# Two relational graph layers and a sheaf layer over 400,000 edges

A Trainium2 kernel in raw Bass, and a series of changes to it. Each change is traced through the code, then its result is given.

The kernel processes 400,000 edges in 125 groups of 3,200, held as 25 columns on 128 partitions, for two relational layers and then a sheaf layer. In the sorted sheaf path, SP loads a window of node rows per group, Pool gathers the source rows, PE and ACT run the hidden layer in seven `QUADS`, and DVE forms the messages. PE then sums messages with one-hot matmuls: `acc` builds the destination sums in `ps_accw`, and `back` builds the source sums in the two `ps_sum` buffers, which DVE adds into SBUF accumulators. PE runs one group ahead, so `turn(g)` issues `rounds` for group g + 1, with `acc(g)` inside it, and then `back(g)`. Every ordering between engines is a counted semaphore, with seeds such as `dve.sem_inc(sh["drained"], 2 * NQ)` for the first groups.

## The inputs

The reference program's inputs, by name, type and shape:

~~~text
x: float32 [12500, 16]
src: int32 [400000]
dst: int32 [400000]
edge_type_8: int32 [400000]
L0_gnn_W1: float32 [8, 16, 16]
L0_gnn_root1: float32 [16, 16]
L0_gnn_b1: float32 [16]
L0_gnn_W2: float32 [8, 16, 16]
L0_gnn_root2: float32 [16, 16]
L0_gnn_b2: float32 [16]
L1_gnn_W1: float32 [64, 32]
L1_gnn_b1: float32 [64]
L1_gnn_W2: float32 [16, 64]
L1_gnn_b2: float32 [16]
~~~

## The kernel

This version passes the check below. Parts that the changes do not touch are left out, as marked.

~~~python
import numpy as np
import concourse.bass as bass
from concourse import mybir
from contextlib import ExitStack
P = 128
N, D, R, E = 12500, 16, 8, 400000
TG = 25
GE = P * TG
NG = E // GE
UNITS = [(0, 13), (13, 25)]
UMAX = 13
W = 128
NB = -(-N // P)
NP = NB * P
NW = NP // W
NACC = NP + W
CB = 7
CN = CB * P
NC = NB // CB
HID = 64
ROW = D + 1
XS = 2 * D
XY = XS + D
XROW = XY + 3 * D // 2
NT = 5
TROWS = NP + P
CHUNKS = [[(0, 4), (4, 8), (8, 12), (12, 13)], [(0, 4), (4, 8), (8, 12)]]
NCH = sum(len(c) for c in CHUNKS)
SPAN = 7
NBS = NB + SPAN - 1
QUADS = [(j, min(j + 4, TG)) for j in range(0, TG, 4)]
NQ = len(QUADS)
VSPLIT = 16
PER_TABLE = [[len(range(k, b - a, NT)) for k in range(NT)] for a, b in UNITS]
T_GROUP = [sum(p[k] for p in PER_TABLE) for k in range(NT)]
GR = 500 // TG
ROWS = -(-NG // GR)
assert GE * NG == E and NC * CB == NB and NG % 2 == 1
class Chain:
    def __init__(self, eng, sem):
        self.eng, self.sem, self.n = eng, sem, 0
    def do(self, ins):
        ins.then_inc(self.sem, 1)
        self.n += 1
    def wait(self, but=0):
        if self.n > but:
            self.eng.wait_ge(self.sem, self.n - but)
    def restart(self):
        if self.n:
            self.wait()
            self.eng.sem_clear(self.sem)
            self.n = 0
def each_group(eng, body, last=NG):
    with eng.Fori(0, last // 2) as h:
        for b in range(2):
            body(h * 2 + b, b, h)
    if last % 2:
        body(last - 1, 0, last // 2)
def build(nc, x, src, dst, et, l0w1, l0r1, l0b1, l0w2, l0r2, l0b2, l1w1, l1b1, l1w2, l1b2, out):
    f32, i32, bf16 = mybir.dt.float32, mybir.dt.int32, mybir.dt.bfloat16
    ALU, ACT = mybir.AluOpType, mybir.ActivationFunctionType
    AX = mybir.AxisListType.X
    RMAX = bass.bass_isa.ReduceOp.max
    ctx = ExitStack()
    with ctx:
        def sb(name, shape, dt=f32):
            return ctx.enter_context(nc.sbuf_tensor(name, shape, dt))
        def sem(name):
            return ctx.enter_context(nc.semaphore(name))
        def sems(tag, names, pairs=""):
            s = {n: sem(f"{tag}_{n}") for n in names.split()}
            s.update({n: [sem(f"{tag}_{n}{k}") for k in range(2)] for n in pairs.split()})
            return s
        def carver(t):
            at = [0]
            def carve(*shape, dt=f32):
                size = int(np.prod(shape))
                words = size if dt != bf16 else -(-size // 2)
                v = t[:, at[0]:at[0] + words]
                at[0] += words
                assert at[0] <= t.shape[1], (at, t.shape)
                if dt != f32:
                    v = v.bitcast(dt)[:, 0:size]
                if len(shape) == 1:
                    return v
                names = "abcd"[:len(shape)]
                return v.rearrange(f"p ({' '.join(names)}) -> p {' '.join(names)}", **dict(zip(names, shape)))
            return carve
        h_table = nc.dram_tensor("h_table", [NP, D], f32).ap()
        x1_table = nc.dram_tensor("x1_table", [NP, XY], f32).ap()
        win_table = nc.dram_tensor("win_table", [TROWS, XROW], f32).ap()
        x1_plain = nc.dram_tensor("x1_plain", [NP, ROW], f32).ap()
        sums = [nc.dram_tensor(f"sums{k}", [TROWS, D], f32).ap() for k in range(NT)]
        block_table = nc.dram_tensor("block_table", [NG, 32], i32).ap()
        edges = sb("edges", [P, 3 * NG * TG])
        src_i, dst_i, typ_i = (edges[:, k * NG * TG:(k + 1) * NG * TG].bitcast(i32).rearrange("p (g j) -> p g j", j=TG)
                               for k in range(3))
        fields = edges[:, 0:2 * NG * TG].bitcast(bf16).rearrange("p (g j f) -> p g j f", j=TG, f=4)
        LO, BLK, DST, TYP = range(4)
        src_s = edges[:, 2 * NG * TG:3 * NG * TG].bitcast(i32).rearrange("p (g j) -> p g j", j=TG)
        agg = sb("agg", [P, NACC])
        big = sb("big", [P, NACC])
        cnt = big[0:R, :]
# ... lines 104 to 191 left out
        acc_odd = carve(NBS, D)
        rows = [xx_both[:, 0:TG * (XY + D)].rearrange("p (j f) -> p j f", f=XY + D), carve(TG, XY + D)]
        acc_w = carve(D)
        msg_rest = carve(TG, D)
# ... lines 196 to 200 left out
        f_qv = carve(TG)
        blk7 = [carve(TG, SPAN) for _ in range(2)]
        f_neg = carve(TG)
        xwin = [carve(XROW) for _ in range(2)]
        msg_part = carve(TG, 3, D, dt=bf16)
        bank = [ctx.enter_context(nc.psum_tensor(f"bank{k}", [P, 512], f32)) for k in range(8)]
        ps_acc, ps_cnt, ps_hist = bank[0], bank[1], bank[2]
        ps_rank, ps_tot, ps_fld = bank[3], bank[4], bank[5]
        ps_E = [bank[3], bank[4]]
        ps_xT = [bank[5], bank[6]]
        ps_o = bank[7]
        ps_t = [bank[1], bank[2]]
        ps_h = [bank[3], bank[4]]
        ps_v, ps_r, ps_s = bank[5], bank[6], bank[7]
        ps_dT, ps_rT, ps_hid, ps_vv, ps_y = bank[1], bank[2], bank[3], [bank[4], bank[5]], bank[6]
        ps_accw, ps_accT = bank[0][:, 0:D], bank[0][0:D, D:D + W]
        ps_sum = [bank[7], ps_hid]
        s_iota, s_consts, s_zeroed, s_loaded, s_dst, s_first, s_row = (
            sem(n) for n in "s_iota s_consts s_zeroed s_loaded s_dst s_first s_row".split())
        s_red, s_redall, s_flag, s_tick, s_vch, s_ach = (
            sem(n) for n in "s_red s_redall s_flag s_tick s_vch s_ach".split())
        s_orig = [sem(f"s_orig{k}") for k in range(2)]
        s_inv, s_E, s_aggc, s_xsc, s_xTp, s_xTc, s_node, s_hnode = (
            sem(n) for n in "s_inv s_E s_aggc s_xsc s_xTp s_xTc s_node s_hnode".split())
        s_nodes, s_htab, s_ztab, s_rows, s_xtab, s_exp, s_act, s_end, s_free, s_sums, s_out = (
            sem(n) for n in "s_nodes s_htab s_ztab s_rows s_xtab s_exp s_act s_end s_free s_sums s_out".split())
        gen = [sems(f"gen{k}", "idx hot acc hhot hist", "xfree gat") for k in range(2)]
        so = sems("sort", "idx part hot acc nlo lohot hist blkhot tot totc base nrl rlhot fld fldps fldc rows rowsps blk",
                  "es esfree xfree gat")
        fa = sems("rel2", "idx part hot acc", "xfree gat")
        gs = sems("sheafg", "idx hot acc tr xt hp hs vd vfree rr rused same msg sp ms idxo", "xfree gat scat")
        s_table = [sem(f"s_table{k}") for k in range(NT)]
        sh = sems("sheaf", "idx hot tr dt xd xdc ttr xt hp hs vd vfree neg srchot msg msgblk acc accc accT sc drained",
                  "xfree gat win winfree")
        NLOAD = 40
        block = ctx.enter_context(nc.Block())
        groups = "(g p j) -> p g j"
        def blocks(ap):
            return ap.rearrange("(b p) d -> p b d", p=P)
        @block.sync
        def _(sp):
            loads = []
            def load(o, i):
                sp.dma_start(o, i, allow_slow_non_contiguous=True).then_inc(s_loaded, 16)
                loads.append(1)
# ... lines 246 to 248 left out
            sp.wait_ge(s_zeroed, 1)
            load(x_node[:, 0:NB - 1, :], blocks(x[0:(NB - 1) * P, :]))
            load(x_node[0:N - (NB - 1) * P, NB - 1, :], x[(NB - 1) * P:N, :])
            for k, (w, r, b) in enumerate(((l0w1, l0r1, l0b1), (l0w2, l0r2, l0b2))):
                load(wrel[k][:, :], w.rearrange("r d f -> (r d) f"))
                load(root[k][0:D, :], r)
                load(root[k][D:ROW, :], b.rearrange("(o f) -> o f", o=1))
            w1T = l1w1.rearrange("h k -> k h")
            for half, (a, b) in enumerate(((0, ROW), (ROW, 0))):
                load(w_hid[a:a + D, half * HID:(half + 1) * HID], w1T[0:D, :])
                load(w_hid[b:b + D, half * HID:(half + 1) * HID], w1T[D:2 * D, :])
                for k in range(4):
                    for end, i in enumerate((half, 1 - half)):
                        load(w_four[end * 4 * D + k * D:end * 4 * D + (k + 1) * D, half * HID:(half + 1) * HID],
                             w1T[i * D:(i + 1) * D, :])
                load(b_hid[half * HID:(half + 1) * HID, :], l1b1.rearrange("(h o) -> h o", o=1))
                load(w_out[half * HID:(half + 1) * HID, half * D:(half + 1) * D], l1w2.rearrange("d h -> h d"))
                load(b_out[:, half * D:(half + 1) * D], l1b2.partition_broadcast(P))
            for k in range(NT):
                load(sums[k].rearrange("(p f) d -> p (f d)", p=P), agg[:, 0:TROWS * D // P])
            load(win_table[NP:TROWS, :], agg[:, 0:XROW])
            assert len(loads) == NLOAD, len(loads)
            def load_edges(n):
                for k, (o, i) in enumerate(((src_i, src), (dst_i, dst), (typ_i, et))):
                    sp.dma_start(o, i.rearrange(groups, p=P, j=TG)).then_inc(s_orig[n], 16)
            sp.wait_ge(s_flag, 1)
            fast = sp.value_load(flag_i[0:1, 0:1], min_val=0, max_val=1)
            with sp.If(fast == 1):
                by_group = [e.rearrange("(g p j) -> g p j", p=P, j=TG) for e in (src, dst, et)]
                def stream(g, b, h):
                    sp.wait_ge(so["esfree"][b], h + 1)
                    for k in range(3):
                        sp.dma_start(es[b][:, k, :], by_group[k][g, :, :]).then_inc(so["es"][b], 16)
                each_group(sp, stream)
                sp.wait_ge(so["rows"], 1)
                sp.dma_start(block_table[:, 0:TG], row_i.rearrange("p (g j) -> p g j", j=TG)).then_inc(so["blk"], 16)
            with sp.Else():
                load_edges(0)
            sp.wait_ge(s_hnode, NC)
            sp.dma_start(blocks(h_table), h_node).then_inc(s_htab, 16)
            sp.wait_ge(s_flag, 2)
            fast2 = sp.value_load(flag_i[0:1, 1:2], min_val=0, max_val=1)
            with sp.If(fast2 == 1):
                sp.sem_inc(s_tick, 1)
            with sp.Else():
                load_edges(1)
            sp.wait_ge(s_ztab, 1)
            with sp.If(fast2 == 1):
                sp.wait_ge(s_rows, 1)
                sp.dma_start(blocks(x1_table), node_rows[:, :, 0:XY]).then_inc(s_xtab, 16)
                sp.dma_start(blocks(win_table[0:NP, :]), node_rows).then_inc(s_xtab, 16)
                sp.wait_ge(s_xtab, 32)
                def window(g, b, h):
                    sp.wait_ge(sh["winfree"][b], h + 1)
                    base = sp.value_load(first_i[0:1, bass.ds(g, 1)], min_val=0, max_val=N - 1)
                    sp.dma_start(xwin[b], win_table[bass.ds(base, W), :]).then_inc(sh["win"][b], 16)
                each_group(sp, window)
            with sp.Else():
                sp.dma_start(blocks(x1_plain)[:, :, 0:D], x_node[:, :, :]).then_inc(s_xtab, 16)
                sp.dma_start(blocks(x1_plain)[:, :, D], deg[:, :], allow_slow_non_contiguous=True).then_inc(s_xtab, 16)
                sp.wait_ge(s_end, 1)
                sp.wait_ge(s_free, 1)
                for k in range(NT):
                    sp.dma_start(tab[k].rearrange("p (b d) -> p b d", d=D), blocks(sums[k][0:NP, :])).then_inc(s_sums, 16)
            sp.wait_ge(s_out, 1)
            sp.dma_start(blocks(out[0:(NB - 1) * P, :]), x_node[:, 0:NB - 1, :]).then_inc(s_out, 16)
            sp.dma_start(out[(NB - 1) * P:N, :], x_node[0:N - (NB - 1) * P, NB - 1, :]).then_inc(s_out, 16)
            sp.wait_ge(s_out, 33)
        LOADED = 16 * NLOAD
        @block.gpsimd
        def _(pool):
            def iota(t, pattern, base=0, mult=0):
                nc.gpsimd.iota(t, pattern, base=base, channel_multiplier=mult,
                               allow_small_or_imprecise_dtypes=True).then_inc(s_iota, 1)
            iota(ident[:, :], [[1, P]], mult=-1)
            iota(iota_w[:, :], [[1, P]])
            iota(iota_r[:, :], [[1, R]])
            iota(expand[:, :], [[1, P]], mult=-D)
            iota(dump[:, :], [[0, 1]], base=NP, mult=1)
            iota(base_tab[:, NG:NG + NW], [[W, NW]])
            iota(earlier[:, :, :], [[-1, TG], [1, TG]])
            def worst(n):
                pool.wait_ge(s_red, n)
                nc.gpsimd.partition_all_reduce(red_all[:, :], red[:, :], P, RMAX).then_inc(s_redall, 1)
# ... lines 333 to 335 left out
            def gather(to, table, at):
                return pool.indirect_dma_start(out=to, out_offset=None, in_=table,
                                               in_offset=bass.IndirectOffsetOnAxis(ap=at, axis=0))
            def rows_general(s, table):
                with pool.Fori(0, NG) as g:
                    for u, (a, b) in enumerate(UNITS):
                        pool.wait_ge(s["xfree"][u], g + 1)
                        pool.sem_inc(s_tick, 1)
                        nc.gpsimd.tensor_copy(idx[u][:, 0:b - a], src_i[:, g, a:b]).then_inc(s["idx"], 1)
                        pool.wait_ge(s["idx"], 2 * g + (u + 1))
                        pool.sem_inc(s_tick, 1)
                        for j in range(b - a):
                            gather(xx[u][:, j, 0:D], table, idx[u][:, j:j + 1]).then_inc(s["gat"][u], 16)
            def rows_by_group(s, table, cols, indices, to):
                def group(g, b, h):
                    pool.wait_ge(s["xfree"][b], h + 1)
                    pool.sem_inc(s_tick, 1)
                    if indices is None:
                        pool.wait_ge(s["es"][b], 48 * h + 48)
                        pool.sem_inc(s_tick, 1)
                    at = es[b][:, 0, :] if indices is None else indices[:, g, :]
                    nc.gpsimd.tensor_copy(idx[b][:, :], at).then_inc(s["idx"], 1)
                    pool.wait_ge(s["idx"], g + 1)
                    pool.sem_inc(s_tick, 1)
                    for j in range(TG):
                        gather(to[b][:, j, 0:cols], table, idx[b][:, j:j + 1]).then_inc(s["gat"][b], 16)
                each_group(pool, group)
            fast = pool.value_load(flag_i[0:1, 0:1], min_val=0, max_val=1)
            with pool.If(fast == 1):
                rows_by_group(so, x, D, None, xx)
                worst(2)
            with pool.Else():
                pool.wait_ge(s_orig[0], 48)
                rows_general(gen[0], x)
            pool.wait_ge(s_flag, 2)
            pool.wait_ge(s_htab, 16)
            fast2 = pool.value_load(flag_i[0:1, 1:2], min_val=0, max_val=1)
            with pool.If(fast2 == 1):
                rows_by_group(fa, h_table, D, src_s, xx)
                pool.wait_ge(s_xtab, 32)
                rows_by_group(sh, x1_table, XY, src_s, rows)
            with pool.Else():
                pool.wait_ge(s_orig[1], 48)
                rows_general(gen[1], h_table)
                pool.wait_ge(s_xtab, 32)
                def gather_unit(u, g):
                    a, b = UNITS[u]
                    pool.wait_ge(gs["xfree"][u], g + 1)
                    pool.sem_inc(s_tick, 1)
                    nc.gpsimd.tensor_copy(idx_s[u], src_i[:, g, a:a + b - a] if b - a == UMAX else src_i[:, g, a - 1:b]
                                          ).then_inc(gs["idx"], 1)
                    nc.gpsimd.tensor_copy(idx_d[u], dst_i[:, g, a:b] if b - a == UMAX else dst_i[:, g, a - 1:b]
                                          ).then_inc(gs["idx"], 1)
# ... lines 389 to 394 left out
                def scatter_unit(u, g):
# ... lines 396 to 400 left out
                    for j in range(b - a):
# ... lines 402 to 406 left out
                        pool.indirect_dma_start(out=sums[k], in_=msum[u][:, j, :], in_offset=None, compute_op=ALU.add,
                                                out_offset=bass.IndirectOffsetOnAxis(ap=idx_o[u][:, j:j + 1], axis=0)
                                                ).then_inc(s_table[k], 16)
                def scattered(u, g):
                    for k in range(NT):
                        done = PER_TABLE[0][k] + (PER_TABLE[1][k] if u else 0)
                        pool.wait_ge(s_table[k], 16 * T_GROUP[k] * g + 16 * done)
                    pool.sem_inc(gs["scat"][u], 1)
# ... lines 415 to 426 left out
        def _(dve):
            V = nc.vector
            ch = Chain(dve, s_vch)
            def in_parts(v, parts, rest):
                ch.do(V.tensor_copy(parts[0], v))
                ch.wait()
                ch.do(V.tensor_tensor(rest, v, parts[0], ALU.subtract))
                ch.wait()
                ch.do(V.tensor_copy(parts[1], rest))
                ch.wait()
                ch.do(V.tensor_tensor(parts[2], rest, parts[1], ALU.subtract))
            for t in (agg, big, x_node, w_hid, w_out, xT_c, ones, ones_b, deg):
                ch.do(V.memset(t[:], 1.0 if t in (ones, ones_b, xT_c) else 0.0))
            ch.wait()
# ... lines 441 to 452 left out
            ch.wait()
            ch.do(V.tensor_tensor(expand[:, :], expand[:, :], band, ALU.mult))
            ch.do(V.tensor_scalar(ident[:, :], ident[:, :], 0.0, None, ALU.is_equal))
            ch.wait()
            ch.do(V.tensor_copy(ident_b[:, :], ident[:, :]))
            ch.wait()
            for s in (gen[0], gen[1], so, fa, gs, sh):
                for t in s["xfree"]:
                    dve.sem_inc(t, 1)
            for s in (s_node, gs["vd"], gs["vfree"], gs["rused"], gs["ms"], *gs["scat"], *so["esfree"],
                      *sh["winfree"], sh["vfree"], sh["xdc"]):
                dve.sem_inc(s, 1)
            dve.sem_inc(sh["drained"], 2 * NQ)
            dve.sem_inc(s_consts, 1)
            dve.wait_ge(s_row, 1)
            ch.do(V.tensor_copy(base_tab[:, 0:NG], ps_acc[:, 0:NG]))
            dve.wait_ge(s_dst, 16)
            dve.wait_ge(s_loaded, LOADED)
            in_parts(w_four, w_part, w_rest)
            place, is_w3 = part_of[:, 0:1], part_of[:, 1:2]
            ch.do(V.tensor_scalar(place, dump[:, 0:1], -float(NP), None, ALU.add))
            ch.wait()
            ch.do(V.tensor_scalar(part_of[:, 1:2], place, 3.0 * D, None, ALU.is_ge))
            ch.do(V.tensor_scalar(part_of[:, 2:3], place, 4.0 * D, None, ALU.is_lt))
            ch.do(V.tensor_scalar(part_of[:, 3:4], place, 7.0 * D, None, ALU.is_ge))
# ... lines 478 to 492 left out
            PART = 5
# ... lines 494 to 517 left out
            def one_hot(o, values, n, width, grid):
                return V.tensor_tensor(o, values.unsqueeze(2).to_broadcast([P, n, width]),
                                       grid.unsqueeze(1).to_broadcast([P, n, width]), ALU.is_equal)
            def by_relation(n, typ, rows, free):
                V.tensor_tensor(typ_x[:, 0:n, :, :], typ_hot[:, 0:n, :].unsqueeze(3).to_broadcast([P, n, R, D]),
                                rows.unsqueeze(2).to_broadcast([P, n, R, D]), ALU.mult).then_inc(free, 1)
            def drain(base, count, s_acc, rows, counts):
                dve.wait_ge(s_acc, count)
                acc = agg[0:rows, bass.ds(base, W)]
                ch.do(V.tensor_tensor(acc, acc, ps_acc[0:rows, 0:W], ALU.add))
                if counts:
                    acc = cnt[:, bass.ds(base, W)]
                    ch.do(V.tensor_tensor(acc, acc, ps_cnt[0:R, 0:W], ALU.add))
            def all_windows(u, g, s, rows, counts):
                a, b = UNITS[u]
                n = b - a
                ch.restart()
                with dve.Fori(0, NW) as w:
                    ch.do(V.tensor_scalar(rel[:, 0:n], dst_i[:, g, a:b], base_tab[:, bass.ds(w + NG, 1)], None,
                                          ALU.subtract))
                    ch.wait()
                    one_hot(dst_hot[:, 0:n, :], rel[:, 0:n], n, W, iota_w[:, :]).then_inc(s["hot"], 1)
                    drain(w * W, g * (2 * NW) + w + (u * NW + 1), s["acc"], rows, counts)
                    ch.restart()
# ... lines 542 to 561 left out
            def relational_and_sort():
                def group(g, b, h):
# ... lines 564 to 582 left out
                    def layer(u):
                        a, c = UNITS[u]
                        n = c - a
                        ch.do(one_hot(typ_hot[:, 0:n, :], e_typ[:, a:c], n, R, iota_r[:, :]))
                        ch.wait()
                        dve.wait_ge(so["gat"][b], 16 * TG * half + 16 * TG)
                        by_relation(n, None, xx[b][:, a:c, 0:D], so["part"] if u == 0 else so["xfree"][b])
                        one_hot(dst_hot[:, 0:n, :], fld[:, a:c, DST], n, W, iota_w[:, :]).then_inc(so["hot"], 1)
                        if u:
                            dve.sem_inc(so["esfree"][b], 1)
                    layer(0)
                    ch.wait()
                    dve.wait_ge(so["base"], g + 1)
                    ch.do(V.tensor_tensor(prod, blk_hot, ps_rank[:, 0:NB].unsqueeze(1).to_broadcast([P, TG, NB]), ALU.mult))
                    ch.wait()
# ... lines 598 to 639 left out
                def group(g, b, h):
                    base = dve.value_load(first_i[0:1, bass.ds(g, 1)], min_val=0, max_val=N - 1)
                    for u, (a, c) in enumerate(UNITS):
                        n = c - a
                        ch.do(one_hot(typ_hot[:, 0:n, :], fields[:, g, a:c, TYP], n, R, iota_r[:, :]))
                        ch.wait()
                        dve.wait_ge(fa["gat"][b], 16 * TG * h + 16 * TG)
                        by_relation(n, None, xx[b][:, a:c, 0:D], fa["part"] if u == 0 else fa["xfree"][b])
                        one_hot(dst_hot[:, 0:n, :], fields[:, g, a:c, DST], n, W, iota_w[:, :]).then_inc(fa["hot"], 1)
                        drain(base, 2 * g + (u + 1), fa["acc"], P, False)
                    ch.restart()
# ... lines 651 to 676 left out
            def wide(s):
                return s[:, :].unsqueeze(2).to_broadcast(full)
# ... lines 679 to 803 left out
            def sheaf_sorted():
                parts = node_rows.bitcast(bf16)
                scaled = node_rows[:, :, XS:XY]
                ch.do(V.tensor_tensor(scaled, y, wide(deg), ALU.mult))
                in_parts(y, [parts[:, :, k * D:(k + 1) * D] for k in range(3)], rest)
                ch.wait()
                ch.do(V.tensor_copy(parts[:, :, 3 * D:4 * D], parts[:, :, 0:D]))
                in_parts(scaled, [parts[:, :, 2 * XY + k * D:2 * XY + (k + 1) * D] for k in range(3)], rest)
                ch.wait()
                dve.sem_inc(s_rows, 1)
                ch.do(V.memset(wide_node[:, :, :], 0.0))
                ch.do(V.memset(acc_odd, 0.0))
                ch.do(V.tensor_scalar(f_neg, fields[:, 0, :, LO], -1.0, None, ALU.mult))
                ch.wait()
                dve.sem_inc(sh["neg"], 1)
                dve.wait_ge(s_xtab, 32)
                def front(g, b):
                    ch.do(one_hot(blk7[b], fields[:, g, :, BLK], TG, SPAN, iota_w[:, 0:SPAN]))
                    one_hot(hot[b], fields[:, g, :, DST], TG, W, iota_w[:, :]).then_inc(sh["hot"], 1)
                def back(g, b, h, ahead=2):
                    dve.wait_ge(sh["vd"], NQ * g + NQ)
                    v2 = f_vv.rearrange("p n s d -> p n (s d)")
                    for k, (a, c) in enumerate(((0, VSPLIT), (VSPLIT, TG))):
                        n = c - a
                        ch.do(V.tensor_tensor(v2[:, a:c, :], ps_vv[k][:, 0:n * 2 * D].rearrange("p (n d) -> p n d", d=2 * D),
                                              b_out[:, :].unsqueeze(1).to_broadcast([P, n, 2 * D]), ALU.add))
                    ch.wait()
                    dve.sem_inc(sh["vfree"], 1)
                    dve.wait_ge(sh["xdc"], g + 2)
                    xu = rows[b][:, :, XS:XY + D].rearrange("p n (s d) -> p n s d", s=2)
                    reflections(TG, f_vv, xu, f_msg, f_m1, f_m2, f_m3, f_small, f_qv)
                    ch.wait()
                    dve.sem_inc(sh["xfree"][b], 1)
                    in_parts(f_msg[:, :, 1, :], [msg_part[:, :, k, :] for k in range(3)], msg_rest)
                    ch.wait()
                    dve.sem_inc(sh["msg"], 1)
                    V.tensor_tensor(msg_blk, blk7[b].unsqueeze(3).to_broadcast([P, TG, SPAN, D]),
                                    f_msg[:, :, 0, :].unsqueeze(2).to_broadcast([P, TG, SPAN, D]),
                                    ALU.mult).then_inc(sh["msgblk"], 1)
                    if ahead == 2:
                        dve.wait_ge(sh["acc"], g + 1)
                        dve.sem_inc(s_tick, 1)
                        dve.wait_ge(sh["msgblk"], g + 1)
                        dve.sem_inc(s_tick, 1)
                        front(g + 2, b)
                    _, regs = nc.values_load_multi_w_load_instructions(
                        block_table[bass.ds(g, 1), 0:TG], engines=[mybir.EngineType.DVE], min_val=0, max_val=NB - 1,
                        skip_runtime_bounds_check_because="a node's number shifted right by 7 is below NB")
                    base = dve.value_load(first_i[0:1, bass.ds(g, 1)], min_val=0, max_val=N - 1)
                    dve.wait_ge(sh["accT"], g + 1)
                    acc = agg[0:D, bass.ds(base, W)]
                    ch.do(V.tensor_tensor(acc, acc, ps_accT, ALU.add))
                    for q, (a, c) in enumerate(QUADS):
                        dve.wait_ge(sh["sc"], NQ * g + (q + 1))
                        for j in range(a, c):
                            acc = acc_src[j % 2].rearrange("p b d -> p (b d)")[:, bass.ds(regs[j] * D, SPAN * D)]
                            ch.wait(1)
                            ch.do(V.tensor_tensor(acc, acc, ps_sum[q % 2][:, (j - a) * SPAN * D:(j - a + 1) * SPAN * D], ALU.add))
                        ch.wait()
                        dve.sem_inc(sh["drained"], 1)
                    if ahead:
                        ch.do(V.tensor_scalar(f_neg, fields[:, g + 1, :, LO], -1.0, None, ALU.mult))
                        ch.wait()
                        dve.sem_inc(sh["neg"], 1)
                    ch.restart()
# ... lines 869 to 903 left out
            with dve.Fori(0, NC) as i:
                V.tensor_copy(agg_c[0:D, :], agg[0:D, bass.ds(i * CN, CN)]).then_inc(s_aggc, 1)
                dve.wait_ge(s_node, i + (2 * NC + 2))
                o = h_node[:, bass.ds(i * CB, CB), :]
# ... lines 908 to 919 left out
        def _(act):
            A = nc.scalar
            ch = Chain(act, s_ach)
            def one_hot(o, negated, done):
                for j in range(TG):
                    ch.do(A.activation(o[:, j, :], iota_w[:, :], ACT.Square, bias=negated[:, j:j + 1]))
                ch.wait()
                A.activation(o, o, ACT.Relu, bias=1.0, scale=-1.0).then_inc(done, 1)
# ... lines 928 to 950 left out
            for phase in range(2):
# ... lines 952 to 955 left out
                with act.Fori(0, NC) as i:
                    A.copy(xs_c[:, :, :], node[:, bass.ds(i * CB, CB), :]).then_inc(s_xsc, 1)
                    act.wait_ge(s_xTp, i + (phase * NC + 1))
                    act.sem_inc(s_tick, 1)
# ... lines 960 to 972 left out
            with act.If(fast2 == 1):
                def squares(a, c):
                    for j in range(a, c):
                        ch.do(A.activation(src_hot[:, j, :], iota_w[:, :], ACT.Square, bias=f_neg[:, j:j + 1]))
                def reduce(g):
                    ch.wait()
                    A.activation(src_hot, src_hot, ACT.Relu, bias=1.0, scale=-1.0).then_inc(sh["srchot"], 1)
                    act.wait_ge(sh["acc"], g + 1)
                    A.copy(acc_w, ps_accw).then_inc(sh["accc"], 1)
                    ch.restart()
                def rounds(g, b, before=None):
# ... lines 984 to 986 left out
                    for k in range(NQ + 2):
                        if k < NQ:
                            m = (QUADS[k][1] - QUADS[k][0]) * P
                            act.wait_ge(sh["tr"], NQ * g + (k + 1))
                            A.copy(f_dT[k % 2][:, 0:m], ps_dT[:, 0:m]).then_inc(sh["dt"], 1)
                        if 0 < k <= NQ:
                            m = (QUADS[k - 1][1] - QUADS[k - 1][0]) * P
                            act.wait_ge(sh["ttr"], NQ * g + k)
                            A.copy(f_xT[(k - 1) % 2][:, 0:m], ps_rT[:, 0:m]).then_inc(sh["xt"], 1)
                        if k > 1:
                            m = (QUADS[k - 2][1] - QUADS[k - 2][0]) * P
                            act.wait_ge(sh["hp"], NQ * g + (k - 1))
                            act.sem_inc(s_tick, 1)
                            A.activation(f_hid[k % 2][:, 0:m], ps_hid[:, 0:m], ACT.Relu, bias=b_hid[:, 0:1]).then_inc(sh["hs"], 1)
                        if k == NQ:
                            act.wait_ge(sh["xd"], g + 1)
# ... lines 1003 to 1007 left out
                def turn(g, b, h):
                    rounds(g + 1, 1 - b, g)
                    reduce(g)
                each_group(act, turn, NG - 1)
                act.wait_ge(sh["neg"], NG)
                act.wait_ge(sh["sc"], NQ * (NG - 1))
                squares(0, TG)
                reduce(NG - 1)
# ... lines 1016 to 1042 left out
        def _(pe):
            mm = nc.tensor.matmul
            def wait(s, value):
                pe.wait_ge(s, value)
                pe.sem_inc(s_tick, 1)
# ... lines 1048 to 1051 left out
            def sums_by_relation(n, counts, s_acc):
                if counts:
                    for j in range(n):
                        mm(ps_cnt[0:R, 0:W], typ_hot[:, j, :], dst_hot[:, j, :], start=j == 0, stop=j == n - 1)
                for j in range(n):
                    last = mm(ps_acc[:, 0:W], typ_x[:, j, :, :].rearrange("p r d -> p (r d)"),
                              dst_hot[:, j, :], start=j == 0, stop=j == n - 1)
                last.then_inc(s_acc, 1)
# ... lines 1060 to 1072 left out
            def relational_and_sort():
                def group(g, b, h):
                    def layer(u):
                        wait(so["hot"], 2 * g + (u + 1))
                        sums_by_relation(UNITS[u][1] - UNITS[u][0], True, so["acc"])
# ... lines 1078 to 1083 left out
                    wait(so["totc"], g + 1)
                    mm(ps_rank[:, 0:NB], tot_T, after[0:NB, 0:NB], start=False, stop=True).then_inc(so["base"], 1)
                    layer(0)
                    wait(so["lohot"], 2 * g + 1)
# ... lines 1088 to 1097 left out
                each_group(pe, group)
                wait(so["rows"], 1)
                for k in range(ROWS):
                    a, b = k * GR * TG, min((k + 1) * GR, NG) * TG
                    last = mm(bank[k][:, 0:b - a], ones[0:1, :], row_f[0:1, a:b], start=True, stop=True)
                last.then_inc(so["rowsps"], 1)
            def relational_sorted():
                with pe.Fori(0, NG) as g:
                    for u, (a, c) in enumerate(UNITS):
                        wait(fa["hot"], 2 * g + (u + 1))
                        sums_by_relation(c - a, False, fa["acc"])
            def nodes(phase):
                with pe.Fori(0, NC) as i:
# ... lines 1111 to 1128 left out
                    last.then_inc(s_node, 1)
            def hidden_layers(tiles, s, rows, xT, hid, at, n0, n_all, v_at, v_wait):
                nch = len(tiles)
                for k in range(nch + 2):
# ... lines 1133 to 1179 left out
            def sheaf_sorted():
                def acc(g, b):
                    wait(sh["msg"], g + 1)
                    for j in range(TG):
                        for k in range(3):
                            last = mm(ps_accw, hot[b][:, j, :], msg_part[:, j, k, :],
                                      start=j == 0 and k == 0, stop=j == TG - 1 and k == 2)
                    last.then_inc(sh["acc"], 1)
                def rounds(g, b, h, between=None):
                    for k in range(NQ + 3):
                        if k:
                            if k <= NQ:
                                wait(sh["dt"], NQ * g + k)
                        else:
                            wait(sh["hot"], g + 1)
                        if k < NQ:
                            a, c = QUADS[k]
                            for j in range(a, c):
                                last = mm(ps_dT[:, (j - a) * P:(j - a + 1) * P], hot[b][:, j, :], ident_b[:, :], start=True, stop=True)
                            last.then_inc(sh["tr"], 1)
                        if k > 1 and k <= NQ + 1:
                            wait(sh["xt"], NQ * g + (k - 1))
                        if 0 < k <= NQ:
                            a, c = QUADS[k - 1]
                            dT = f_dT[(k - 1) % 2]
                            parts = xwin[b].bitcast(bf16)
                            if k == 1:
                                wait(sh["win"][b], 16 * h + 16)
                                wait(sh["gat"][b], 16 * TG * h + 16 * TG)
                                wait(sh["xdc"], g + 1)
                            for j in range(a, c):
                                for i in range(3):
                                    last = mm(ps_y[:, j * D:(j + 1) * D], dT[:, (j - a) * P:(j - a + 1) * P],
                                              parts[:, 2 * XY + i * D:2 * XY + (i + 1) * D], start=i == 0, stop=i == 2)
                            if k == NQ:
                                last.then_inc(sh["xd"], 1)
                            for j in range(a, c):
                                mm(ps_rT[0:4 * D, (j - a) * P:(j - a + 1) * P], rows[b][:, j, 0:XS].bitcast(bf16), ident_b[:, :],
                                   start=True, stop=True)
                            mm(ps_rT[4 * D:8 * D, 0:(c - a) * P], parts[:, 0:4 * D], dT[:, 0:(c - a) * P],
                               start=True, stop=True).then_inc(sh["ttr"], 1)
                        if k > 2:
                            wait(sh["hs"], NQ * g + (k - 2))
                        if 1 < k <= NQ + 1:
                            if k == 2:
                                wait(sh["drained"], NQ * g + NQ // 2 * 2)
                            m = (QUADS[k - 2][1] - QUADS[k - 2][0]) * P
                            for i in range(2):
                                last = mm(ps_hid[:, 0:m], w_split[i][:, :], f_xT[k % 2][:, 0:m], start=i == 0, stop=i == 1)
                            last.then_inc(sh["hp"], 1)
                        if k == NQ + 1:
                            pe.sem_inc(sh["winfree"][b], 1)
                        if k > 2:
                            a, c = QUADS[k - 3]
                            if k == 3:
                                wait(sh["vfree"], g + 1)
                            for j in range(a, c):
                                o = ps_vv[j // VSPLIT][:, (j % VSPLIT) * 2 * D:(j % VSPLIT + 1) * 2 * D]
                                last = mm(o, f_hid[(k - 3) % 2][:, (j - a) * P:(j - a + 1) * P], w_out[:, :], start=True, stop=True)
                            last.then_inc(sh["vd"], 1)
                        if k == NQ - 1 and between:
                            between()
                def back(g):
                    wait(sh["msgblk"], g + 1)
                    wait(sh["srchot"], g + 1)
                    for q, (a, c) in enumerate(QUADS):
                        wait(sh["drained"], NQ * g + (2 * NQ + q - 1))
                        for j in range(a, c):
                            last = mm(ps_sum[q % 2][:, (j - a) * SPAN * D:(j - a + 1) * SPAN * D], src_hot[:, j, :],
                                      msg_blk[:, j, :, :].rearrange("p s d -> p (s d)"), start=True, stop=True)
                        last.then_inc(sh["sc"], 1)
                        if q == 1:
                            wait(sh["accc"], g + 1)
                            mm(ps_accT, acc_w, ident[:, :], start=True, stop=True).then_inc(sh["accT"], 1)
                rounds(0, 0, 0)
                def turn(g, b, h):
                    rounds(g + 1, 1 - b, h + b, lambda: acc(g, b))
                    back(g)
                each_group(pe, turn, NG - 1)
# ... lines 1259 to 1284 left out
_INS = ['x', 'src', 'dst', 'edge_type_8', 'L0_gnn_W1', 'L0_gnn_root1', 'L0_gnn_b1', 'L0_gnn_W2', 'L0_gnn_root2', 'L0_gnn_b2', 'L1_gnn_W1', 'L1_gnn_b1', 'L1_gnn_W2', 'L1_gnn_b2']
def kernel(**inputs):
# ... lines 1287 to 1292 left out
    for name in _INS:
        a = _np.ascontiguousarray(inputs[name])
        arrays[f"in_{name}"] = a
        args.append(nc.dram_tensor(f"in_{name}", a.shape, _mybir.dt.from_np(a.dtype), kind="ExternalInput").ap())
    args.append(nc.dram_tensor("out", (12500, 16), _mybir.dt.float32, kind="ExternalOutput").ap())
# ... lines 1298 to 1301 left out
~~~

## The check

Each version is built for the chip and then run in the instruction-level simulator with its race detector on. The run must end, and the outputs must be finite and agree with the reference within bounds. A version can fail by a data race (a PSUM bank conflict among them), a semaphore race, a deadlock, NaN or inf, wrong values, a read of memory that it has not written, or a refusal by the build. The simulator fills memory that was never written with NaN and refuses most reads of bytes that still belong to an earlier tile.

## Change 1, to the kernel above

~~~diff
--- before.py
+++ after.py
@@ -28,6 +28,8 @@
 NCH = sum(len(c) for c in CHUNKS)
 SPAN = 7
 NBS = NB + SPAN - 1
+HALVES = [0, 4, 7, 11, 14, 18, 21, TG]
+SUMMED = list(zip(HALVES, HALVES[1:]))
 QUADS = [(j, min(j + 4, TG)) for j in range(0, TG, 4)]
 NQ = len(QUADS)
 VSPLIT = 16
@@ -214,7 +216,7 @@
         ps_v, ps_r, ps_s = bank[5], bank[6], bank[7]
         ps_dT, ps_rT, ps_hid, ps_vv, ps_y = bank[1], bank[2], bank[3], [bank[4], bank[5]], bank[6]
         ps_accw, ps_accT = bank[0][:, 0:D], bank[0][0:D, D:D + W]
-        ps_sum = [bank[7], ps_hid]
+        ps_sum = [bank[7], bank[0][:, D + W:D + W + 3 * SPAN * D]]
         s_iota, s_consts, s_zeroed, s_loaded, s_dst, s_first, s_row = (
             sem(n) for n in "s_iota s_consts s_zeroed s_loaded s_dst s_first s_row".split())
         s_red, s_redall, s_flag, s_tick, s_vch, s_ach = (
@@ -462,7 +464,7 @@
             for s in (s_node, gs["vd"], gs["vfree"], gs["rused"], gs["ms"], *gs["scat"], *so["esfree"],
                       *sh["winfree"], sh["vfree"], sh["xdc"]):
                 dve.sem_inc(s, 1)
-            dve.sem_inc(sh["drained"], 2 * NQ)
+            dve.sem_inc(sh["drained"], NQ)
             dve.sem_inc(s_consts, 1)
             dve.wait_ge(s_row, 1)
             ch.do(V.tensor_copy(base_tab[:, 0:NG], ps_acc[:, 0:NG]))
@@ -853,7 +855,7 @@
                     dve.wait_ge(sh["accT"], g + 1)
                     acc = agg[0:D, bass.ds(base, W)]
                     ch.do(V.tensor_tensor(acc, acc, ps_accT, ALU.add))
-                    for q, (a, c) in enumerate(QUADS):
+                    for q, (a, c) in enumerate(SUMMED):
                         dve.wait_ge(sh["sc"], NQ * g + (q + 1))
                         for j in range(a, c):
                             acc = acc_src[j % 2].rearrange("p b d -> p (b d)")[:, bass.ds(regs[j] * D, SPAN * D)]
@@ -1242,8 +1244,8 @@
                 def back(g):
                     wait(sh["msgblk"], g + 1)
                     wait(sh["srchot"], g + 1)
-                    for q, (a, c) in enumerate(QUADS):
-                        wait(sh["drained"], NQ * g + (2 * NQ + q - 1))
+                    for q, (a, c) in enumerate(SUMMED):
+                        wait(sh["drained"], NQ * g + (NQ + q - 1))
                         for j in range(a, c):
                             last = mm(ps_sum[q % 2][:, (j - a) * SPAN * D:(j - a + 1) * SPAN * D], src_hot[:, j, :],
                                       msg_blk[:, j, :, :].rearrange("p s d -> p (s d)"), start=True, stop=True)
~~~

The change regroups the DVE and PE summation by `SUMMED`, moves the odd `ps_sum` buffer from `ps_hid` into spare columns of `bank[0]`, and lowers the initial `drained` count and `back`'s waits by `NQ`. Two things are to be checked: whether the odd `ps_sum` groups fit beside `ps_accw` and `ps_accT` without disturbing them, and whether every remaining wait on `drained` is reachable where PE executes it.

`bank[0]` has 512 fp32 columns. `ps_accw` takes columns 0 to 15 and `ps_accT` 16 to 143. Odd groups of `SUMMED` have three members, so `3 * SPAN * D` = 336 columns end at 480, and nothing overlaps. The bank is shared all the same: `back` writes group 1 there before `wait(sh["accc"], g + 1)`, and ACT raises `srchot` before its `A.copy(acc_w, ps_accw)`, so that read is unordered. This collision lies in `back(0)`, which PE enters only after `rounds` for group 1.

The seed of `drained` is now 7, while `rounds` keeps `wait(sh["drained"], NQ * g + NQ // 2 * 2)` at `k == 2`. Group 0 asks for 6 and passes. Group 1 asks for 13, which is six drains of group 0 on top of 7. DVE performs those in its own `back(0)`, behind `dve.wait_ge(sh["acc"], g + 1)`. That `acc` comes from `between()` at `k == NQ - 1` = 6 of the same `rounds` call, where PE stands at k = 2. Each drain also needs `sc` from PE's `back(0)`. PE waits for DVE, DVE waits for PE, and `drained` stays at 7.

Verdict: it deadlocks.

Result: the version deadlocked.

~~~text
DeadlockException: Deadlock detected!
simulate(): machine quiescent with 5 timeline(s) still parked — deadlock:
  Core 0: PE waits for DVE, DVE waits for PE.
  The program has branches, so an instruction said to be still to come may never run.
  Core 0: PE is stuck at I-7229 (EventSemaphore, just before kernel.py:1230): sheaf_drained (Sem234) is 7 and must be >= 13. DVE I-3253 (EventSemaphore, just after kernel.py:863) would add 1, but comes 26 instructions after I-3116, where DVE is stuck; 34 more instructions would add to it.
  Core 0: DVE is stuck at I-3116 (EventSemaphore, just before kernel.py:521): sheaf_acc (Sem230) is 0 and must be >= 1. PE I-7445 (Matmult, kernel.py:1187) would add 1, but comes 199 instructions after I-7229, where PE is stuck; 2 more instructions would add to it.
[cut]
~~~

## Change 2, to the kernel above

~~~diff
--- before.py
+++ after.py
@@ -28,6 +28,8 @@
 NCH = sum(len(c) for c in CHUNKS)
 SPAN = 7
 NBS = NB + SPAN - 1
+HALVES = [0, 4, 7, 11, 14, 18, 21, TG]
+SUMMED = list(zip(HALVES, HALVES[1:]))
 QUADS = [(j, min(j + 4, TG)) for j in range(0, TG, 4)]
 NQ = len(QUADS)
 VSPLIT = 16
@@ -214,7 +216,7 @@
         ps_v, ps_r, ps_s = bank[5], bank[6], bank[7]
         ps_dT, ps_rT, ps_hid, ps_vv, ps_y = bank[1], bank[2], bank[3], [bank[4], bank[5]], bank[6]
         ps_accw, ps_accT = bank[0][:, 0:D], bank[0][0:D, D:D + W]
-        ps_sum = [bank[7], ps_hid]
+        ps_sum = [bank[7], bank[0][:, D + W:D + W + 3 * SPAN * D]]
         s_iota, s_consts, s_zeroed, s_loaded, s_dst, s_first, s_row = (
             sem(n) for n in "s_iota s_consts s_zeroed s_loaded s_dst s_first s_row".split())
         s_red, s_redall, s_flag, s_tick, s_vch, s_ach = (
@@ -462,7 +464,7 @@
             for s in (s_node, gs["vd"], gs["vfree"], gs["rused"], gs["ms"], *gs["scat"], *so["esfree"],
                       *sh["winfree"], sh["vfree"], sh["xdc"]):
                 dve.sem_inc(s, 1)
-            dve.sem_inc(sh["drained"], 2 * NQ)
+            dve.sem_inc(sh["drained"], NQ)
             dve.sem_inc(s_consts, 1)
             dve.wait_ge(s_row, 1)
             ch.do(V.tensor_copy(base_tab[:, 0:NG], ps_acc[:, 0:NG]))
@@ -853,7 +855,7 @@
                     dve.wait_ge(sh["accT"], g + 1)
                     acc = agg[0:D, bass.ds(base, W)]
                     ch.do(V.tensor_tensor(acc, acc, ps_accT, ALU.add))
-                    for q, (a, c) in enumerate(QUADS):
+                    for q, (a, c) in enumerate(SUMMED):
                         dve.wait_ge(sh["sc"], NQ * g + (q + 1))
                         for j in range(a, c):
                             acc = acc_src[j % 2].rearrange("p b d -> p (b d)")[:, bass.ds(regs[j] * D, SPAN * D)]
@@ -1221,8 +1223,6 @@
                         if k > 2:
                             wait(sh["hs"], NQ * g + (k - 2))
                         if 1 < k <= NQ + 1:
-                            if k == 2:
-                                wait(sh["drained"], NQ * g + NQ // 2 * 2)
                             m = (QUADS[k - 2][1] - QUADS[k - 2][0]) * P
                             for i in range(2):
                                 last = mm(ps_hid[:, 0:m], w_split[i][:, :], f_xT[k % 2][:, 0:m], start=i == 0, stop=i == 1)
@@ -1242,8 +1242,8 @@
                 def back(g):
                     wait(sh["msgblk"], g + 1)
                     wait(sh["srchot"], g + 1)
-                    for q, (a, c) in enumerate(QUADS):
-                        wait(sh["drained"], NQ * g + (2 * NQ + q - 1))
+                    for q, (a, c) in enumerate(SUMMED):
+                        wait(sh["drained"], NQ * g + (NQ + q - 1))
                         for j in range(a, c):
                             last = mm(ps_sum[q % 2][:, (j - a) * SPAN * D:(j - a + 1) * SPAN * D], src_hot[:, j, :],
                                       msg_blk[:, j, :, :].rearrange("p s d -> p (s d)"), start=True, stop=True)
~~~

The change regroups summation by `SUMMED`, moves the odd `ps_sum` buffer into `bank[0]`, lowers the `drained` seed and `back`'s waits by `NQ`, and deletes the `drained` wait in `rounds`. Two things are to be checked: whether `back` overwrites each `ps_sum` half only after DVE has drained it, and whether odd-group matmuls in `bank[0]` leave `ps_accw` and `ps_accT` intact for their readers.

With a seed of 7, `wait(sh["drained"], NQ * g + (NQ + q - 1))` asks for 7g + q - 1 real drains. From q = 2 on, that covers group q - 2, the last user of the same half; at q = 1 it covers every drain of the edge groups before g. At q = 0 it leaves out group 6 of g - 1, but `wait(sh["msgblk"], g + 1)` covers it: DVE issues that product after `back(g - 1)`, whose last `ch.wait()` follows the adds. Both halves hold.

In `reduce(g)` ACT raises `srchot` with the Relu, then waits for `acc`, then runs `A.copy(acc_w, ps_accw)`, reading `bank[0]` on 128 partitions. PE's `back(g)` waits for `msgblk`, `srchot` and `drained`. At q = 1 it writes `bank[0]` from column 144, and `wait(sh["accc"], g + 1)` stands after those matmuls. Once `srchot` has fired, no line orders PE's write against ACT's read. Their columns differ, but the Trainium skill's page "PSUM — Partial Sum Buffer" states that two engines on one bank and quadrant collide even at disjoint columns. `ps_accT` is safe, since q = 3 waits for two drains made after its add; `ps_accw` is not.

Verdict: it fails with a data race.

Result: the version failed with a data race.

~~~text
PsumBankConflict: PSUM bank conflict (core 0): PE WRITE(bank0) and the earlier Activation READ(bank0) both use PSUM bank 0, partitions 0-31, and nothing orders them: the earlier instruction is Activation instruction #6909 and engine PE is only synchronized with Activation instructions through #6908. Two engines may not access one 2048-byte PSUM bank within the same 32-partition quadrant at the same time, reads included and whether or not their bytes overlap (here partitions 0-127 on Activation and 0-127 on PE): the bank is one single-ported RAM per partition and the hardware does not arbitrate. On trn2 the NEFF runs to completion and NRT reports TRAINIUM_NC_ERROR_TYPE_PSUM_COLLISION (NRT_EXEC_COMPLETED_WITH_ERR, code 1004), a colliding read can return corrupted data and a colliding Activation or DVE write is mostly dropped; measured for every pairing of a PE write, an Activation read or write and a DVE read or write in one block, clean across quadrants and across banks. Order the two with a semaphore wait, or put them on different banks. (neuron-cc's scheduler fences such pairs, in a pass concourse does not run; Tile serializes the accesses to each PSUM bank.)
[cut]
~~~

## Change 3, to the kernel above

~~~diff
--- before.py
+++ after.py
@@ -372,8 +372,8 @@
             fast2 = pool.value_load(flag_i[0:1, 1:2], min_val=0, max_val=1)
             with pool.If(fast2 == 1):
                 rows_by_group(fa, h_table, D, src_s, xx)
-                pool.wait_ge(s_xtab, 32)
-                rows_by_group(sh, x1_table, XY, src_s, rows)
+                pool.wait_ge(s_xtab, 16)
+                rows_by_group(sh, x1_table[:, 0:XY], XY, src_s, rows)
             with pool.Else():
                 pool.wait_ge(s_orig[1], 48)
                 rows_general(gen[1], h_table)
@@ -462,7 +462,7 @@
             for s in (s_node, gs["vd"], gs["vfree"], gs["rused"], gs["ms"], *gs["scat"], *so["esfree"],
                       *sh["winfree"], sh["vfree"], sh["xdc"]):
                 dve.sem_inc(s, 1)
-            dve.sem_inc(sh["drained"], 2 * NQ)
+            dve.sem_inc(sh["drained"], NQ)
             dve.sem_inc(s_consts, 1)
             dve.wait_ge(s_row, 1)
             ch.do(V.tensor_copy(base_tab[:, 0:NG], ps_acc[:, 0:NG]))
~~~

The change lowers the gpsimd wait on `s_xtab` to 16, slices `x1_table` to its first `XY` columns for the gather, and seeds `drained` with `NQ`. Two things are to be checked: whether `s_xtab` at 16 means that all of `x1_table` has landed, and whether the `drained` waits in `rounds` and `back` can be met from the new seed.

In the `fast2 == 1` branch SP issues two DMAs back to back, into `x1_table` and into `win_table[0:NP, :]`, each with `.then_inc(s_xtab, 16)`. SP's first wait on the semaphore, for 32, follows both. The slice `x1_table[:, 0:XY]` is the whole table, so Pool's gathers read the same bytes as before, now behind `pool.wait_ge(s_xtab, 16)`. The Trainium skill's page "DMA: Bandwidth & Descriptors" states that a DMA's engines finish independently and that, with two DMAs in flight on one semaphore, the later one's increments can fill the earlier one's count. Sixteen can therefore be reached partly by `win_table` while rows of `x1_table` have not landed. This is a semaphore race, and it could harm a chip as well.

The seed is also a fault. With 7, `rounds` for group 1 asks for 13 at `k == 2`, six drains of group 0 that only follow PE's later `back(0)`. That point lies behind `rounds(0, 0, 0)`, whose `wait(sh["gat"][b], 16 * TG * h + 16 * TG)` needs 400 from gathers that Pool issues after its `s_xtab` wait, so the race is met first.

Verdict: it fails with a semaphore race.

Result: the version failed with a semaphore race.

~~~text
SemaphoreRace: Pool (I-947) waits for semaphore $127 s_xtab >= 16, which can be met by SP (I-171) (incremented it to 16) and also by SP (I-172) (incremented it to 32): on hardware the wait may pass after either.
~~~
